# A change to a kernel

A Trainium2 kernel in Tile for eight cores. Each change is traced through the code before it is run; then its result is given, and at the end why.

## The reference

~~~python
import numpy as np
import jax
import jax.numpy as jnp
def _softmax(x, axis=-1):
    return jax.nn.softmax(x, axis=axis)
def _gelu(x):
    return jax.nn.gelu(x, approximate=True)
def _silu(x):
    return jax.nn.silu(x)
def _sigmoid(x):
    return jax.nn.sigmoid(x)
def _layernorm(x, axis=-1, eps=1e-05):
    m = jnp.mean(x, axis=axis, keepdims=True)
    v = jnp.var(x, axis=axis, keepdims=True)
    return (x - m) / jnp.sqrt(v + eps)
def _scatter_add(tgt, idx, src, axis=0):
    return tgt.at[idx].add(src)
def _segment_sum(src, seg, n):
    return jax.ops.segment_sum(src, seg, n)
kernel_name = 'mk_prb_d1_jaxref_r4_7d77a6'
def setup_float32(seed: int=0):
    np.random.seed(seed)
    _w = jnp.asarray
    def _L0_attn_setup():
        import jax, jax.numpy as jnp
        import numpy as np
        HEADS = 16
        DIM_HEAD = 64
        ROT_DIM = 32
        SCALE = DIM_HEAD ** (-0.5)
        def _rope(x):
            n = x.shape[2]
            inv_freq = 1.0 / 10000.0 ** (jnp.arange(0, ROT_DIM, 2, dtype=jnp.float32) / ROT_DIM)
            ang = jnp.arange(n, dtype=jnp.float32)[:, None] * inv_freq[None, :]
            cos, sin = (jnp.cos(ang), jnp.sin(ang))
            x_rot, x_pass = (x[..., :ROT_DIM], x[..., ROT_DIM:])
            x1 = x_rot[..., 0::2]
            x2 = x_rot[..., 1::2]
            y1 = x1 * cos - x2 * sin
            y2 = x2 * cos + x1 * sin
            y = jnp.stack([y1, y2], axis=-1).reshape(x_rot.shape)
            return jnp.concatenate([y, x_pass], axis=-1)
        key = jax.random.key(0)
        ks = jax.random.split(key, 5)
        b, n, d = (4, 512, 256)
        inner = HEADS * DIM_HEAD
        return {'queries': jax.random.normal(ks[0], (b, n, d), jnp.float32), 'Wq': jax.random.normal(ks[1], (d, inner), jnp.float32) * d ** (-0.5), 'Wkv': jax.random.normal(ks[2], (d, 2 * inner), jnp.float32) * d ** (-0.5), 'Wout': jax.random.normal(ks[3], (inner, d), jnp.float32) * inner ** (-0.5), 'bout': jnp.zeros((d,), jnp.float32)}
    _L0_attn_in = _L0_attn_setup()
    def _L0_ffn_setup():
        import jax, jax.numpy as jnp
        import numpy as np
        BLOCK = 16
        _GRID = jnp.array([0.0, 0.5, 1.0, 1.5, 2.0, 3.0, 4.0, 6.0], dtype=jnp.float32)
        _MID = jnp.array([0.25, 0.75, 1.25, 1.75, 2.5, 3.5, 5.0], dtype=jnp.float32)
        def fp4_quant_dequant(x):
            shape = x.shape
            xb = x.reshape(shape[:-1] + (shape[-1] // BLOCK, BLOCK))
            scale = jnp.max(jnp.abs(xb), axis=-1, keepdims=True) / 6.0
            scale = jnp.maximum(scale, jnp.float32(1e-12))
            xn = xb / scale
            idx = jnp.searchsorted(_MID, jnp.abs(xn))
            q = _GRID[idx] * jnp.sign(xn) * scale
            return q.reshape(shape)
        def fp4_linear(x, w):
            xq = fp4_quant_dequant(x)
            wq = fp4_quant_dequant(w)
            return jnp.einsum('bsk,nk->bsn', xq, wq)
        key = jax.random.key(0)
        k1, k2, k3, k4 = jax.random.split(key, 4)
        H, I = (256, 704)
        x = jax.random.normal(k1, (4, 1024, H), dtype=jnp.float32)
        w_gate = jax.random.normal(k2, (I, H), dtype=jnp.float32) * 0.02
        w_up = jax.random.normal(k3, (I, H), dtype=jnp.float32) * 0.02
        w_down = jax.random.normal(k4, (H, I), dtype=jnp.float32) * 0.02
        return {'x': x, 'w_gate': w_gate, 'w_up': w_up, 'w_down': w_down}
    _L0_ffn_in = _L0_ffn_setup()
    _d = {'L0_attn_queries': _L0_attn_in['queries'], 'L0_attn_Wq': _L0_attn_in['Wq'], 'L0_attn_Wkv': _L0_attn_in['Wkv'], 'L0_attn_Wout': _L0_attn_in['Wout'], 'L0_attn_bout': _L0_attn_in['bout'], 'L0_ffn_w_gate': _L0_ffn_in['w_gate'], 'L0_ffn_w_up': _L0_ffn_in['w_up'], 'L0_ffn_w_down': _L0_ffn_in['w_down']}
    _x0 = _d['L0_attn_queries']
    _d['L0_attn_queries'] = jax.random.normal(jax.random.fold_in(jax.random.key(0), 1), (4, 1024, 256), dtype=_x0.dtype)
    del _x0
    return _d
def reference_float32(L0_attn_queries, L0_attn_Wq, L0_attn_Wkv, L0_attn_Wout, L0_attn_bout, L0_ffn_w_gate, L0_ffn_w_up, L0_ffn_w_down):
    def _L0_attn_ref(queries, Wq, Wkv, Wout, bout):
        import jax, jax.numpy as jnp
        import numpy as np
        HEADS = 16
        DIM_HEAD = 64
        ROT_DIM = 32
        SCALE = DIM_HEAD ** (-0.5)
        def _rope(x):
            n = x.shape[2]
            inv_freq = 1.0 / 10000.0 ** (jnp.arange(0, ROT_DIM, 2, dtype=jnp.float32) / ROT_DIM)
            ang = jnp.arange(n, dtype=jnp.float32)[:, None] * inv_freq[None, :]
            cos, sin = (jnp.cos(ang), jnp.sin(ang))
            x_rot, x_pass = (x[..., :ROT_DIM], x[..., ROT_DIM:])
            x1 = x_rot[..., 0::2]
            x2 = x_rot[..., 1::2]
            y1 = x1 * cos - x2 * sin
            y2 = x2 * cos + x1 * sin
            y = jnp.stack([y1, y2], axis=-1).reshape(x_rot.shape)
            return jnp.concatenate([y, x_pass], axis=-1)
        b, n, _ = queries.shape
        q = queries @ Wq
        kv = queries @ Wkv
        k, v = jnp.split(kv, 2, axis=-1)
        split_heads = lambda t: t.reshape(b, n, HEADS, DIM_HEAD).transpose(0, 2, 1, 3)
        q, k, v = (split_heads(q), split_heads(k), split_heads(v))
        q, k = (_rope(q), _rope(k))
        sim = jnp.einsum('bhid,bhjd->bhij', q, k) * SCALE
        attn = jax.nn.softmax(sim, axis=-1)
        out = jnp.einsum('bhij,bhjd->bhid', attn, v)
        out = out.transpose(0, 2, 1, 3).reshape(b, n, HEADS * DIM_HEAD)
        return out @ Wout + bout
    def _L0_ffn_ref(x, w_gate, w_up, w_down):
        import jax, jax.numpy as jnp
        import numpy as np
        BLOCK = 16
        _GRID = jnp.array([0.0, 0.5, 1.0, 1.5, 2.0, 3.0, 4.0, 6.0], dtype=jnp.float32)
        _MID = jnp.array([0.25, 0.75, 1.25, 1.75, 2.5, 3.5, 5.0], dtype=jnp.float32)
        def fp4_quant_dequant(x):
            shape = x.shape
            xb = x.reshape(shape[:-1] + (shape[-1] // BLOCK, BLOCK))
            scale = jnp.max(jnp.abs(xb), axis=-1, keepdims=True) / 6.0
            scale = jnp.maximum(scale, jnp.float32(1e-12))
            xn = xb / scale
            idx = jnp.searchsorted(_MID, jnp.abs(xn))
            q = _GRID[idx] * jnp.sign(xn) * scale
            return q.reshape(shape)
        def fp4_linear(x, w):
            xq = fp4_quant_dequant(x)
            wq = fp4_quant_dequant(w)
            return jnp.einsum('bsk,nk->bsn', xq, wq)
        gate = fp4_linear(x, w_gate)
        y = fp4_linear(x, w_up)
        h = jax.nn.silu(gate) * y
        return fp4_linear(h, w_down)
    x = L0_attn_queries
    xn = _layernorm(x, axis=-1)
    x = x + _L0_attn_ref(xn, L0_attn_Wq, L0_attn_Wkv, L0_attn_Wout, L0_attn_bout) + _L0_ffn_ref(xn, L0_ffn_w_gate, L0_ffn_w_up, L0_ffn_w_down)
    return x
_drawn_inputs = setup_float32
def setup_float32(seed=0):
    import zlib
    import numpy as np
    out = dict(_drawn_inputs(seed))
    spreads = {'L0_attn_bout': (0.0, 0.1)}
    factors = {}
    for name, (base, spread) in spreads.items():
        noise = np.random.default_rng([zlib.crc32(name.encode()), seed]).standard_normal(out[name].shape)
        drawn = base * np.exp(spread * noise) if base else spread * noise
        out[name] = jnp.asarray(drawn.astype(out[name].dtype))
    for name, factor in factors.items():
        out[name] = (out[name] * factor).astype(out[name].dtype)
    return out
def setup_inputs():
    return {k: jnp.asarray(v).astype(jnp.bfloat16) for k, v in setup_float32(0).items()}
def reference(**inputs):
    out = reference_float32(**{k: v.astype(jnp.float32) for k, v in inputs.items()})
    return jax.tree.map(lambda v: v.astype(jnp.bfloat16), out)
~~~

## The kernel

This version passes the check below.

~~~python
import numpy as np
from concourse import bass, mybir
from concourse.libnrt import (
    PhysicalAddress,
    get_dma_mask_from_physical,
    logical_to_physical_core_id,
)
from concourse.masks import make_identity
BF = mybir.dt.bfloat16
F32 = mybir.dt.float32
ALU = mybir.AluOpType
ACT = mybir.ActivationFunctionType
AX = mybir.AxisListType
ENG = mybir.EngineType
NTOK = 1024
HALF = 512
NP = 4
NKT = 8
RN22 = float(2.0**22)
TIE = float(1.0 - 2.0**-22)
def input_shard_spec():
    return {
        "L0_attn_queries": (("core_a", "core_b"), None, None),
        "L0_ffn_w_gate": (("core_a", "core_b", "hbm"), None),
        "L0_ffn_w_up": (("core_a", "core_b", "hbm"), None),
        "L0_ffn_w_down": (("core_a", "core_b", "hbm"), None),
    }
def _rope_tables():
    inv = 1.0 / 10000.0 ** (np.arange(0, 32, 2, dtype=np.float32) / np.float32(32))
    ang = np.arange(NTOK, dtype=np.float32)[:, None] * inv[None, :].astype(np.float32)
    cos, sin = np.cos(ang).astype(np.float32), np.sin(ang).astype(np.float32)
    c = np.ones((64, NTOK), np.float32)
    s = np.zeros((64, NTOK), np.float32)
    c[0:32:2], c[1:32:2] = cos.T, cos.T
    s[0:32:2], s[1:32:2] = -sin.T, sin.T
    tab = np.stack([np.concatenate([c, c]), np.concatenate([s, s])], axis=1)
    return np.concatenate([tab, tab[:, :, :HALF]], axis=2)
def kernel(tc, ins, outs):
    nc = tc.nc
    x_in = ins["L0_attn_queries"]
    wq_in, wkv_in = ins["L0_attn_Wq"], ins["L0_attn_Wkv"]
    wo_in, bo_in = ins["L0_attn_Wout"], ins["L0_attn_bout"]
    wg_in, wu_in, wd_in = ins["L0_ffn_w_gate"], ins["L0_ffn_w_up"], ins["L0_ffn_w_down"]
    out = outs[0]
    groups = [list(range(8))]
    import ml_dtypes
    table = nc.inline_tensor(_rope_tables().astype(ml_dtypes.bfloat16), name="rope_table")
    hh = nc.partition_id() % 2
    oth = 1 - hh
    from contextlib import ExitStack
    with ExitStack() as es:
        const = es.enter_context(tc.sbuf_pool(name="const", bufs=1))
        small = es.enter_context(tc.sbuf_pool(name="small", bufs=4))
        rope = es.enter_context(tc.sbuf_pool(name="rope", bufs=3))
        ptp = es.enter_context(tc.sbuf_pool(name="pt", bufs=2))
        ffn = es.enter_context(tc.sbuf_pool(name="ffn", bufs=2))
        dram = es.enter_context(tc.tile_pool(name="dram", bufs=1, space=bass.MemoryType.DRAM))
        psS = es.enter_context(tc.psum_pool(name="psS", bufs=3))
        psM = es.enter_context(tc.psum_pool(name="psM", bufs=2))
        xt = const.tile([128, 8, 256], BF, name="xt")
        for blk, sel in ((0, oth), (1, hh)):
            nc.sync.dma_start(
                out=xt[:, blk * 4 : blk * 4 + 4, :],
                in_=x_in[0, bass.ds(sel * HALF, HALF), :].rearrange("(t p) d -> p t d", p=128),
            )
        wq = const.tile([128, 2, 512], BF, name="wq")
        wk = const.tile([128, 2, 512], BF, name="wk")
        wv = const.tile([128, 2, 512], BF, name="wv")
        nc.scalar.dma_start(out=wk[:], in_=wkv_in[:, bass.ds(hh * 512, 512)].rearrange("(c p) n -> p c n", p=128))
        nc.scalar.dma_start(out=wq[:], in_=wq_in[:, bass.ds(hh * 512, 512)].rearrange("(c p) n -> p c n", p=128))
        tab = const.tile([128, 2, NTOK], BF, name="tab")
        nc.sync.dma_start(out=tab[:], in_=table[:, :, bass.ds(oth * HALF, NTOK)])
        nc.scalar.dma_start(out=wv[:], in_=wkv_in[:, bass.ds(hh * 512 + 1024, 512)].rearrange("(c p) n -> p c n", p=128))
        wf = const.tile([128, 3, 176], BF, name="wf")
        for i, w in enumerate((wg_in, wu_in, wd_in)):
            nc.sync.dma_start(out=wf[:, i, :], in_=w[:, :].flatten().rearrange("(p f) -> p f", p=128))
        bo = const.tile([128, 256], BF, name="bo")
        nc.sync.dma_start(out=bo[:], in_=bo_in[None, :].broadcast_to((128, 256)))
        wo = const.tile([128, 2, 4, 256], BF, name="wo")
        nc.sync.dma_start(out=wo[:, 0], in_=wo_in[bass.ds(hh * 512, 512), :].rearrange("(c p) n -> p c n", p=128))
        nc.sync.dma_start(out=wo[:, 1], in_=wo_in[bass.ds(oth * 512, 512), :].rearrange("(c p) n -> p c n", p=128))
        ident = const.tile([128, 128], BF, name="ident")
        make_identity(nc, ident[:])
        st = const.tile([128, 8, 6], F32, name="st")
        mv = const.tile([128, 8, 2], F32, name="mv")
        rstd = const.tile([128, 8], F32, name="rstd")
        xn = const.tile([128, 8, 256], BF, name="xn")
        xnf = const.tile([128, 4, 256], F32, name="xnf")
        xnT = const.tile([128, 2, NTOK], BF, name="xnT")
        for b in range(2):
            bs = slice(b * 4, b * 4 + 4)
            for t in range(b * 4, b * 4 + 4):
                nc.vector.bn_stats(out=st[:, t, :], in_=xt[:, t, :])
                nc.vector.bn_aggr(out=mv[:, t, :], in_=st[:, t, :])
            sd = small.tile([128, 4], F32, name="sd")
            nc.vector.tensor_scalar(out=sd[:], in0=mv[:, bs, 1], scalar1=1e-5, scalar2=None, op0=ALU.add)
            nc.scalar.activation(out=sd[:], in_=sd[:], func=ACT.Sqrt)
            nc.vector.reciprocal(out=rstd[:, bs], in_=sd[:])
            for t in range(b * 4, b * 4 + 4):
                nc.vector.tensor_scalar(
                    out=xn[:, t, :], in0=xt[:, t, :], scalar1=mv[:, t, 0:1], scalar2=rstd[:, t : t + 1],
                    op0=ALU.subtract, op1=ALU.mult,
                )
            for tp in range(2):
                ps = psM.tile([128, 2, 2, 128], BF, name="m", tag="m")
                for i in range(2):
                    t = b * 4 + tp * 2 + i
                    for c in range(2):
                        nc.tensor.transpose(out=ps[:, c, i, :], in_=xn[:, t, c * 128 : c * 128 + 128], identity=ident[:])
                t0 = (b * 4 + tp * 2) * 128
                nc.scalar.copy(out=xnT[:, :, t0 : t0 + 256], in_=ps[:].rearrange("p c i q -> p c (i q)"))
        def quant(src, dst, n, sp, eng):
            nb = n // 16
            P = src.shape[0]
            am = sp.tile([P, nb], F32, name="q_am")
            nc.vector.tensor_reduce(out=am[:], in_=src.rearrange("p (b k) -> p b k", k=16), axis=AX.X, op=ALU.max, apply_absolute_value=True)
            sc = sp.tile([P, nb], F32, name="q_sc")
            nc.vector.tensor_scalar(out=sc[:], in0=am[:], scalar1=1.0 / 6.0, scalar2=1e-12, op0=ALU.mult, op1=ALU.max)
            rs = sp.tile([P, nb], F32, name="q_rs")
            nc.vector.reciprocal(out=rs[:], in_=sc[:])
            v = sp.tile([P, n], F32, name="q_v")
            v3 = v[:].rearrange("p (b k) -> p b k", k=16)
            nc.vector.scalar_tensor_tensor(
                out=v3, in0=src.rearrange("p (b k) -> p b k", k=16), scalar=TIE,
                in1=rs[:].unsqueeze(2).broadcast_to((P, nb, 16)), op0=ALU.mult, op1=ALU.mult,
            )
            cc = sp.tile([P, n], F32, name="q_c")
            nc.vector.tensor_scalar(
                out=cc[:].bitcast(mybir.dt.int32), in0=v[:].bitcast(mybir.dt.int32), scalar1=0x7FFFFFFF, scalar2=None,
                op0=ALU.bitwise_and,
            )
            nc.vector.tensor_scalar(out=cc[:], in0=cc[:], scalar1=1.0, scalar2=RN22, op0=ALU.max, op1=ALU.mult)
            t = sp.tile([P, n], F32, name="q_t")
            eng.tensor_tensor(out=t[:], in0=v[:], in1=cc[:], op=ALU.add)
            q = v
            eng.tensor_tensor(out=q[:], in0=t[:], in1=cc[:], op=ALU.subtract)
            nc.vector.tensor_tensor(
                out=dst.rearrange("p (b k) -> p b k", k=16), in0=q[:].rearrange("p (b k) -> p b k", k=16),
                in1=sc[:].unsqueeze(2).broadcast_to((P, nb, 16)), op=ALU.mult,
            )
        wqd = const.tile([128, 528], BF, name="wqd")
        quant(wf[:].rearrange("p a b -> p (a b)"), wqd[:], 528, ffn, nc.gpsimd)
        wdr = dram.tile([3, 22528], BF, name="wdr")
        nc.sync.dma_start(out=wdr[:, :].rearrange("a (p f) -> p a f", p=128), in_=wqd[:].rearrange("p (a f) -> p a f", a=3))
        wrow = const.tile([88, 2, 256], BF, name="wrow")
        nc.sync.dma_start(out=wrow[:], in_=wdr[0:2, :].rearrange("a (p f) -> p a f", p=88))
        wdrow = const.tile([32, 768], BF, name="wdrow")
        nc.gpsimd.memset(wdrow[:, 704:768], 0.0)
        nc.sync.dma_start(out=wdrow[:, 0:704], in_=wdr[2, :].rearrange("(p f) -> p f", p=32))
        wmine = const.tile([128, 544], BF, name="wmine")
        wall = const.tile([128, 8, 544], BF, name="wall")
        def job_wT():
            ps = psM.tile([128, 1024], BF, name="m", tag="m")
            for i in range(2):
                for c in range(2):
                    o = (i * 2 + c) * 88
                    nc.tensor.transpose(out=ps[:, o : o + 88], in_=wrow[:, i, c * 128 : c * 128 + 128], identity=ident[0:88, 0:88])
            for c in range(6):
                o = 352 + c * 32
                nc.tensor.transpose(out=ps[:, o : o + 32], in_=wdrow[:, c * 128 : c * 128 + 128], identity=ident[0:32, 0:32])
            nc.vector.tensor_copy(out=wmine[:], in_=ps[:, 0:544])
            with tc.collective(replica_groups=groups, shared_outs=[wall[:]], sems=1) as cc:
                (recv,) = cc.sems
                inc = cc.remote_dma_broadcast_einops(wall[:], wmine[:], remote_sem=recv, repeat="R p f -> S p R f")
                cc.wait_inc(recv, inc, acquire=[wall[:]])
        QT = const.tile([128, NP, NTOK], BF, name="QT")
        KT = const.tile([128, NP, NTOK], BF, name="KT")
        V = const.tile([128, NKT, 8, 65], BF, name="V")
        nc.gpsimd.memset(V[:, :, :, 64:65], 1.0)
        wqs = const.tile([128, 2, 512], BF, name="wqs")
        wks = const.tile([128, 2, 512], BF, name="wks")
        for w, ws in ((wk, wks), (wq, wqs)):
            wv_ = w[:].rearrange("p c (n two) -> p c n two", two=2)
            ws_ = ws[:].rearrange("p c (n two) -> p c n two", two=2)
            for j in range(2):
                nc.gpsimd.tensor_copy(out=ws_[:, :, :, j], in_=wv_[:, :, :, 1 - j])
        def job_qk(w, ws, dst, p, qb):
            sl = slice(qb * 512, qb * 512 + 512)
            ps0 = psM.tile([128, 512], F32, name="m", tag="m")
            for c in range(2):
                nc.tensor.matmul(ps0[:], lhsT=w[:, c, p * 128 : p * 128 + 128], rhs=xnT[:, c, sl], start=c == 0, stop=c == 1)
            t1 = rope.tile([128, 512], BF, name="t1")
            nc.vector.tensor_tensor(out=t1[:], in0=ps0[:], in1=tab[:, 0, sl], op=ALU.mult)
            ps1 = psM.tile([128, 512], F32, name="m", tag="m")
            for c in range(2):
                nc.tensor.matmul(ps1[:], lhsT=ws[:, c, p * 128 : p * 128 + 128], rhs=xnT[:, c, sl], start=c == 0, stop=c == 1)
            t2 = rope.tile([128, 512], BF, name="t2")
            nc.vector.tensor_tensor(out=t2[:], in0=ps1[:], in1=tab[:, 1, sl], op=ALU.mult)
            nc.gpsimd.tensor_tensor(out=dst[:, p, sl], in0=t1[:], in1=t2[:], op=ALU.add)
        def job_v(kt):
            ps = psM.tile([128, 512], F32, name="m", tag="m")
            for c in range(2):
                nc.tensor.matmul(ps[:], lhsT=xnT[:, c, kt * 128 : kt * 128 + 128], rhs=wv[:, c, :], start=c == 0, stop=c == 1)
            nc.scalar.copy(out=V[:, kt, :, 0:64], in_=ps[:].rearrange("p (h d) -> p h d", d=64))
        OT = [const.tile([128, NP, 512], BF, name=f"OT{q}") for q in range(2)]
        OR = const.tile([128, NP, 512], BF, name="OR")
        PT = {}
        def emit_s(p, qb, kt):
            if kt == 0:
                PT[p, qb] = ptp.tile([128, NKT, 2, 512], BF, name="PT")
            s = psS.tile([128, 2, 512], F32, name="s")
            for h in range(2):
                r = slice(h * 64, h * 64 + 64)
                nc.tensor.matmul(
                    s[:, h, :], lhsT=KT[r, p, kt * 128 : kt * 128 + 128], rhs=QT[r, p, qb * 512 : qb * 512 + 512],
                    start=True, stop=True, tile_position=(h * 64, 0),
                )
            return s
        def emit_exp(p, qb, kt, s):
            nc.scalar.activation(out=PT[p, qb][:, kt], in_=s[:], func=ACT.Exp, scale=0.125)
        On = {}
        def job_pv(p, qb, h):
            pt = PT[p, qb]
            if h == 0:
                On[p, qb] = small.tile([128, 4, 128], BF, name="On")
            ps = psM.tile([128, 4, 65], F32, name="m", tag="m")
            for qt in range(4):
                for kt in range(NKT):
                    nc.tensor.matmul(
                        ps[:, qt, :], lhsT=pt[:, kt, h, qt * 128 : qt * 128 + 128], rhs=V[:, kt, 2 * p + h, :],
                        start=kt == 0, stop=kt == NKT - 1,
                    )
            rec = small.tile([128, 4], F32, name="rec")
            nc.vector.reciprocal(out=rec[:], in_=ps[:, :, 64])
            nc.vector.tensor_tensor(
                out=On[p, qb][:, :, h * 64 : h * 64 + 64], in0=ps[:, :, 0:64],
                in1=rec[:].unsqueeze(2).broadcast_to((128, 4, 64)), op=ALU.mult,
            )
        def job_ot(p, qb):
            ps = psM.tile([128, 512], BF, name="m", tag="m")
            for qt in range(4):
                nc.tensor.transpose(out=ps[:, qt * 128 : qt * 128 + 128], in_=On[p, qb][:, qt, :], identity=ident[:])
            nc.scalar.copy(out=OT[qb][:, p, :], in_=ps[:])
        def job_exchange():
            with tc.collective(replica_groups=groups, shared_outs=[OR[:]], sems=2) as cc:
                recv, passed = cc.sems
                met = cc.remote_sem_update_broadcast(passed).ins
                for arm in tc.SwitchCoreId([ENG.Pool], n=512):
                    rank = arm.logical % 8
                    lp = arm.logical - rank + (rank ^ 1)
                    pd = logical_to_physical_core_id(lp, arm.node_id_4, trn_type="TRN2")
                    mask = get_dma_mask_from_physical(arm.pa.phys, pd)
                    pa = PhysicalAddress.from_phys(pd)
                    cc.remote_dma_fused([
                        bass.RemoteDMATransfer(
                            dma_engine_mask=mask, srcs=[OT[0][:]],
                            dsts=[bass.Dst(OR[:], rid=pa.rid, pnc=pa.pnc, write_sem=recv.sem)],
                            alu_op=bass.HOSTGEN_ALU_COPY,
                        )
                    ])
                cc.wait_inc(recv, 16, acquire=[OR[:]])
                cc.wait_inc(passed, met.remote_sem_inc(), acquire=[OR[:]])
        xq = const.tile([128, 4, 256], BF, name="xq")
        xqT = const.tile([128, 2, 512], BF, name="xqT")
        acc = const.tile([128, 4, 256], F32, name="acc")
        def job_xq(tp):
            for t in (tp * 2, tp * 2 + 1):
                nc.vector.tensor_scalar(
                    out=xnf[:, t, :], in0=xt[:, 4 + t, :], scalar1=mv[:, 4 + t, 0:1], scalar2=rstd[:, 4 + t : 5 + t],
                    op0=ALU.subtract, op1=ALU.mult,
                )
                nc.gpsimd.tensor_tensor(out=acc[:, t, :], in0=xt[:, 4 + t, :], in1=bo[:], op=ALU.add)
            quant(xnf[:, tp * 2 : tp * 2 + 2, :].rearrange("p t d -> p (t d)"),
                  xq[:, tp * 2 : tp * 2 + 2, :].rearrange("p t d -> p (t d)"), 512, ffn, nc.gpsimd)
        def job_xqT(tp):
            ps = psM.tile([128, 2, 2, 128], BF, name="m", tag="m")
            for i in range(2):
                for c in range(2):
                    nc.tensor.transpose(out=ps[:, c, i, :], in_=xq[:, tp * 2 + i, c * 128 : c * 128 + 128], identity=ident[:])
            nc.vector.tensor_copy(out=xqT[:, :, tp * 256 : tp * 256 + 256], in_=ps[:].rearrange("p c i q -> p c (i q)"))
        hq = [const.tile([128, 768], BF, name=f"hq{t}") for t in range(4)]
        for t in range(4):
            nc.gpsimd.memset(hq[t][:, 704:768], 0.0)
        hT = const.tile([128, 4, 6, 128], BF, name="hT")
        hf = {}
        def job_gu(t, j):
            if j == 0:
                hf[t] = ffn.tile([128, 704], F32, name="hf")
            pg = psM.tile([128, 352], F32, name="m", tag="m")
            for c in range(2):
                nc.tensor.matmul(pg[:], lhsT=xqT[:, c, t * 128 : t * 128 + 128], rhs=wall[:, j * 4 : j * 4 + 4, c * 88 : c * 88 + 88], start=c == 0, stop=c == 1)
            th = ffn.tile([128, 352], F32, name="th")
            nc.scalar.activation(out=th[:], in_=pg[:], func=ACT.Tanh, scale=0.5)
            ha = ffn.tile([128, 352], F32, name="ha")
            nc.vector.scalar_tensor_tensor(out=ha[:], in0=th[:], scalar=1.0, in1=pg[:], op0=ALU.add, op1=ALU.mult)
            pu = psM.tile([128, 352], F32, name="m", tag="m")
            for c in range(2):
                nc.tensor.matmul(pu[:], lhsT=xqT[:, c, t * 128 : t * 128 + 128], rhs=wall[:, j * 4 : j * 4 + 4, 176 + c * 88 : 264 + c * 88], start=c == 0, stop=c == 1)
            nc.vector.scalar_tensor_tensor(out=hf[t][:, j * 352 : j * 352 + 352], in0=ha[:], scalar=0.5, in1=pu[:], op0=ALU.mult, op1=ALU.mult)
        def job_hq(t):
            quant(hf[t][:], hq[t][:, 0:704], 704, ffn, nc.gpsimd)
        def job_hT(t):
            ps = psM.tile([128, 6, 128], BF, name="m", tag="m")
            for c in range(6):
                nc.tensor.transpose(out=ps[:, c, :], in_=hq[t][:, c * 128 : c * 128 + 128], identity=ident[:])
            nc.vector.tensor_copy(out=hT[:, t], in_=ps[:])
        def job_down(t):
            ps = psM.tile([128, 256], F32, name="m", tag="m")
            for c in range(6):
                nc.tensor.matmul(ps[:], lhsT=hT[:, t, c, :], rhs=wall[:, :, 352 + c * 32 : 384 + c * 32], start=c == 0, stop=c == 5)
            nc.vector.tensor_tensor(out=acc[:, t, :], in0=ps[:], in1=acc[:, t, :], op=ALU.add)
        fin = const.tile([128, 4, 256], BF, name="fin")
        def job_out(t):
            ps = psM.tile([128, 256], F32, name="m", tag="m")
            k = 0
            for o, src in ((1, OR), (0, OT[1])):
                for p in range(NP):
                    nc.tensor.matmul(ps[:], lhsT=src[:, p, t * 128 : t * 128 + 128], rhs=wo[:, o, p, :], start=k == 0, stop=k == 7)
                    k += 1
            nc.vector.tensor_tensor(out=fin[:, t, :], in0=ps[:], in1=acc[:, t, :], op=ALU.add)
        job_qk(wk, wks, KT, 0, 0)
        job_qk(wq, wqs, QT, 0, 0)
        job_qk(wk, wks, KT, 0, 1)
        fill = []
        add = lambda cost, fn, *a: fill.append((cost, lambda: fn(*a)))
        blocks = [(p, qb) for qb in range(2) for p in range(NP)]
        plan = {i: [] for i in range(9)}
        put = lambda i, cost, fn, *a: plan[i].append((cost, lambda: fn(*a)))
        for kt in range(8):
            put(0, 0.55, job_v, kt)
        for i, (p, qb) in enumerate(blocks):
            if i > 0:
                for h in range(2):
                    put(i, 1.2, job_pv, *blocks[i - 1], h)
            if i + 1 < len(blocks):
                np_, nq = blocks[i + 1]
                if nq == 0:
                    put(i, 1.05, job_qk, wk, wks, KT, np_, 0)
                    put(i, 1.05, job_qk, wk, wks, KT, np_, 1)
                put(i, 1.05, job_qk, wq, wqs, QT, np_, nq)
            if i > 0:
                put(i, 0.3, job_ot, *blocks[i - 1])
            if i == 0:
                put(0, 0.6, job_wT)
                put(0, 0.0, job_xq, 0)
                put(0, 0.0, job_xq, 1)
            if i == 2:
                put(2, 0.3, job_xqT, 0)
                put(2, 0.3, job_xqT, 1)
            if i in (3, 4, 5, 6):
                t = i - 3
                put(i, 0.8, job_gu, t, 0)
                put(i, 0.8, job_gu, t, 1)
                put(i, 0.0, job_hq, t)
            if i in (4, 5, 6, 7):
                t = i - 4
                put(i, 0.5, job_hT, t)
                put(i, 0.8, job_down, t)
            if i == 4:
                put(4, 0.0, job_exchange)
        with tc.manual_schedule(engines={ENG.PE}):
            for i, (p, qb) in enumerate(blocks):
                jobs = plan[i]
                tot = sum(c for c, _ in jobs)
                done = 0.0
                k = 0
                for b in range(4):
                    u = [(kt, emit_s(p, qb, kt)) for kt in (2 * b, 2 * b + 1)]
                    for kt, s in u:
                        emit_exp(p, qb, kt, s)
                    while k < len(jobs) and (b == 3 or done < tot * (b + 1) / 4 - 1e-6):
                        done += jobs[k][0]
                        jobs[k][1]()
                        k += 1
            for h in range(2):
                job_pv(NP - 1, 1, h)
            job_ot(NP - 1, 1)
            for t in range(4):
                job_out(t)
        every = const.tile([128, 8, 4, 256], BF, name="every")
        with tc.collective(replica_groups=groups, shared_outs=[every[:]], sems=1) as cc:
            (recv,) = cc.sems
            inc = cc.remote_dma_broadcast_einops(
                every[:].rearrange("p r t d -> p r (t d)"), fin[:].rearrange("p t d -> p (t d)"),
                remote_sem=recv, repeat="R p f -> S p R f")
            cc.wait_inc(recv, inc, acquire=[every[:]])
        o = out[:, :, :].rearrange("b (h t p) d -> p (b h) t d", h=2, p=128)
        for r in range(8):
            eng = nc.sync if r % 2 else nc.scalar
            eng.dma_start(out=o[:, r], in_=every[:, r])
~~~

## The check

Each version is built for the chip and then run in the instruction-level simulator with its race detector on. The run must end, and the outputs must be finite and agree with the reference within bounds. A version can fail by a data race, a semaphore race, a deadlock, NaN or inf, wrong values, a read of memory that it has not written, or a refusal by the build. The simulator fills memory that was never written with NaN and refuses most reads of bytes that still belong to an earlier tile. Tile gives a tile its slot at its first write; tiles of one tag take their slots in the order in which the code first writes them, while other ready work may be reordered; a deadlock over slots is found when the kernel is built.

## Change 1, to the kernel above

~~~diff
--- before.py
+++ after.py
@@ -18,6 +18,8 @@
 NKT = 8
 RN22 = float(2.0**22)
 TIE = float(1.0 - 2.0**-22)
+GUARD_MID = float(127 << 23)
+GUARD_DEV = float(96 << 23)
 def input_shard_spec():
     return {
         "L0_attn_queries": (("core_a", "core_b"), None, None),
@@ -192,8 +194,11 @@
             for c in range(2):
                 nc.tensor.matmul(ps[:], lhsT=xnT[:, c, kt * 128 : kt * 128 + 128], rhs=wv[:, c, :], start=c == 0, stop=c == 1)
             nc.scalar.copy(out=V[:, kt, :, 0:64], in_=ps[:].rearrange("p (h d) -> p h d", d=64))
-        OT = [const.tile([128, NP, 512], BF, name=f"OT{q}") for q in range(2)]
-        OR = const.tile([128, NP, 512], BF, name="OR")
+        OTX = [const.tile([128, NP * 512 + 64], BF, name=f"OT{q}") for q in range(2)]
+        ORX = const.tile([128, NP * 512 + 64], BF, name="OR")
+        split = lambda t: t[:, 0 : NP * 512].rearrange("p (a q) -> p a q", a=NP)
+        recs = lambda t: t[:, NP * 512 : NP * 512 + 64].bitcast(F32)
+        OT, OR = [split(t) for t in OTX], split(ORX)
         PT = {}
         def emit_s(p, qb, kt):
             if kt == 0:
@@ -220,11 +225,11 @@
                         ps[:, qt, :], lhsT=pt[:, kt, h, qt * 128 : qt * 128 + 128], rhs=V[:, kt, 2 * p + h, :],
                         start=kt == 0, stop=kt == NKT - 1,
                     )
-            rec = small.tile([128, 4], F32, name="rec")
-            nc.vector.reciprocal(out=rec[:], in_=ps[:, :, 64])
+            rec = recs(OTX[qb])[:, (2 * p + h) * 4 : (2 * p + h) * 4 + 4]
+            nc.vector.reciprocal(out=rec, in_=ps[:, :, 64])
             nc.vector.tensor_tensor(
                 out=On[p, qb][:, :, h * 64 : h * 64 + 64], in0=ps[:, :, 0:64],
-                in1=rec[:].unsqueeze(2).broadcast_to((128, 4, 64)), op=ALU.mult,
+                in1=rec.unsqueeze(2).broadcast_to((128, 4, 64)), op=ALU.mult,
             )
         def job_ot(p, qb):
             ps = psM.tile([128, 512], BF, name="m", tag="m")
@@ -232,7 +237,7 @@
                 nc.tensor.transpose(out=ps[:, qt * 128 : qt * 128 + 128], in_=On[p, qb][:, qt, :], identity=ident[:])
             nc.scalar.copy(out=OT[qb][:, p, :], in_=ps[:])
         def job_exchange():
-            with tc.collective(replica_groups=groups, shared_outs=[OR[:]], sems=2) as cc:
+            with tc.collective(replica_groups=groups, shared_outs=[ORX[:]], sems=2) as cc:
                 recv, passed = cc.sems
                 met = cc.remote_sem_update_broadcast(passed).ins
                 for arm in tc.SwitchCoreId([ENG.Pool], n=512):
@@ -243,13 +248,13 @@
                     pa = PhysicalAddress.from_phys(pd)
                     cc.remote_dma_fused([
                         bass.RemoteDMATransfer(
-                            dma_engine_mask=mask, srcs=[OT[0][:]],
-                            dsts=[bass.Dst(OR[:], rid=pa.rid, pnc=pa.pnc, write_sem=recv.sem)],
+                            dma_engine_mask=mask, srcs=[OTX[0][:]],
+                            dsts=[bass.Dst(ORX[:], rid=pa.rid, pnc=pa.pnc, write_sem=recv.sem)],
                             alu_op=bass.HOSTGEN_ALU_COPY,
                         )
                     ])
-                cc.wait_inc(recv, 16, acquire=[OR[:]])
-                cc.wait_inc(passed, met.remote_sem_inc(), acquire=[OR[:]])
+                cc.wait_inc(recv, 16, acquire=[ORX[:]])
+                cc.wait_inc(passed, met.remote_sem_inc(), acquire=[ORX[:]])
         xq = const.tile([128, 4, 256], BF, name="xq")
         xqT = const.tile([128, 2, 512], BF, name="xqT")
         acc = const.tile([128, 4, 256], F32, name="acc")
@@ -367,6 +372,91 @@
             job_ot(NP - 1, 1)
             for t in range(4):
                 job_out(t)
+        ones = const.tile([128, 1], BF, name="ones")
+        nc.gpsimd.memset(ones[:], 1.0)
+        dev = const.tile([128, 2, 32], F32, name="dev")
+        for i, t in enumerate((ORX, OTX[1])):
+            nc.vector.tensor_scalar(
+                out=dev[:, i, :], in0=recs(t).bitcast(mybir.dt.int32), scalar1=GUARD_MID, scalar2=None, op0=ALU.subtract,
+            )
+        big = const.tile([128, 1], F32, name="big")
+        nc.vector.tensor_reduce(out=big[:], in_=dev[:].rearrange("p a b -> p (a b)"), axis=AX.X, op=ALU.max, apply_absolute_value=True)
+        bad = const.tile([128, 1], BF, name="bad")
+        nc.vector.tensor_scalar(out=bad[:], in0=big[:], scalar1=GUARD_DEV, scalar2=None, op0=ALU.is_gt)
+        psb = psM.tile([1, 1], F32, name="m", tag="m")
+        nc.tensor.matmul(psb[:], lhsT=bad[:], rhs=ones[:], start=True, stop=True)
+        cnt = const.tile([1, 1], mybir.dt.int32, name="cnt")
+        nc.vector.tensor_copy(out=cnt[:], in_=psb[:])
+        unsafe = nc.values_load(cnt[0:1, 0:1], min_val=0, max_val=128)
+        def slow_pair(p):
+            cols = bass.ds(p * 128, 128)
+            w3 = [small.tile([128, 2, 128], BF, name=f"w3{i}") for i in range(3)]
+            for i, src in enumerate((wq_in[:, cols], wkv_in[:, cols], wkv_in[:, bass.ds(p * 128 + 1024, 128)])):
+                nc.sync.dma_start(out=w3[i][:], in_=src.rearrange("(c p) n -> p c n", p=128))
+            wo3 = small.tile([128, 256], BF, name="wo3")
+            nc.sync.dma_start(out=wo3[:], in_=wo_in[cols, :])
+            for i, dst, halves in ((0, QT, (1,)), (1, KT, (0, 1))):
+                ws = small.tile([128, 2, 128], BF, name="ws")
+                a, b_ = (t[:].rearrange("p c (n two) -> p c n two", two=2) for t in (w3[i], ws))
+                for j in range(2):
+                    nc.vector.tensor_copy(out=b_[:, :, :, j], in_=a[:, :, :, 1 - j])
+                for hf_ in halves:
+                    sl = slice(hf_ * 512, hf_ * 512 + 512)
+                    tt = []
+                    for k, w in enumerate((w3[i], ws)):
+                        ps = psM.tile([128, 512], F32, name="m", tag="m")
+                        for c in range(2):
+                            nc.tensor.matmul(ps[:], lhsT=w[:, c, :], rhs=xnT[:, c, sl], start=c == 0, stop=c == 1)
+                        tt.append(rope.tile([128, 512], BF, name=f"t{k + 1}"))
+                        nc.vector.tensor_tensor(out=tt[k][:], in0=ps[:], in1=tab[:, k, sl], op=ALU.mult)
+                    nc.vector.tensor_tensor(out=dst[:, 0, sl], in0=tt[0][:], in1=tt[1][:], op=ALU.add)
+            for g in range(2):
+                ps = psM.tile([128, 4, 128], F32, name="m", tag="m")
+                for k in range(4):
+                    kt = g * 4 + k
+                    for c in range(2):
+                        nc.tensor.matmul(ps[:, k, :], lhsT=xnT[:, c, kt * 128 : kt * 128 + 128], rhs=w3[2][:, c, :], start=c == 0, stop=c == 1)
+                nc.vector.tensor_copy(
+                    out=V[:, g * 4 : g * 4 + 4, 0:2, 0:64], in_=ps[:].rearrange("p k (h d) -> p k h d", d=64)
+                )
+            for t in range(4):
+                on = small.tile([128, 128], BF, name="on3")
+                for h in range(2):
+                    r = slice(h * 64, h * 64 + 64)
+                    s = psS.tile([128, 2, 512], F32, name="s")
+                    for k in range(2):
+                        nc.tensor.matmul(
+                            s[:, k, :], lhsT=QT[r, 0, 512 + t * 128 : 640 + t * 128], rhs=KT[r, 0, k * 512 : k * 512 + 512],
+                            start=True, stop=True, tile_position=(h * 64, 0),
+                        )
+                    mx = small.tile([128, 1], F32, name="mx")
+                    nc.vector.tensor_reduce(out=mx[:], in_=s[:].rearrange("p a b -> p (a b)"), axis=AX.X, op=ALU.max)
+                    nc.vector.tensor_scalar(out=mx[:], in0=mx[:], scalar1=-0.125, scalar2=None, op0=ALU.mult)
+                    pt = ptp.tile([128, NKT, 2, 512], BF, name="PT")
+                    pr = pt[:, 0, :, :].rearrange("p a b -> p (a b)")
+                    nc.scalar.activation(out=pr, in_=s[:].rearrange("p a b -> p (a b)"), func=ACT.Exp, scale=0.125, bias=mx[:])
+                    ps = psM.tile([128, 1024], BF, name="m", tag="m")
+                    for kt in range(NKT):
+                        nc.tensor.transpose(out=ps[:, kt * 128 : kt * 128 + 128], in_=pr[:, kt * 128 : kt * 128 + 128], identity=ident[:])
+                    pq = pt[:, 1, :, :].rearrange("p a b -> p (a b)")
+                    nc.vector.tensor_copy(out=pq, in_=ps[:])
+                    po = psM.tile([128, 65], F32, name="m", tag="m")
+                    for kt in range(NKT):
+                        nc.tensor.matmul(po[:], lhsT=pq[:, kt * 128 : kt * 128 + 128], rhs=V[:, kt, h, :], start=kt == 0, stop=kt == NKT - 1)
+                    rc = small.tile([128, 1], F32, name="rc")
+                    nc.vector.reciprocal(out=rc[:], in_=po[:, 64:65])
+                    nc.vector.tensor_scalar(out=on[:, r], in0=po[:, 0:64], scalar1=rc[:], scalar2=None, op0=ALU.mult)
+                ps = psM.tile([128, 128], BF, name="m", tag="m")
+                nc.tensor.transpose(out=ps[:], in_=on[:], identity=ident[:])
+                ot = small.tile([128, 128], BF, name="ot3")
+                nc.vector.tensor_copy(out=ot[:], in_=ps[:])
+                pf = psM.tile([128, 256], F32, name="m", tag="m")
+                nc.tensor.matmul(pf[:], lhsT=ot[:], rhs=wo3[:], start=True, stop=True)
+                nc.vector.tensor_tensor(out=acc[:, t, :], in0=pf[:], in1=acc[:, t, :], op=ALU.add)
+        with tc.If(unsafe > 0):
+            with tc.For_i(0, 2 * NP, 1) as p:
+                slow_pair(p)
+            nc.vector.tensor_copy(out=fin[:], in_=acc[:])
         every = const.tile([128, 8, 4, 256], BF, name="every")
         with tc.collective(replica_groups=groups, shared_outs=[every[:]], sems=1) as cc:
             (recv,) = cc.sems
~~~

### Trace

1. Hunks in order.
 - Constants: GUARD_MID = 127<<23 and GUARD_DEV = 96<<23, as floats.
 - `OT`/`OR` become views of `OTX`/`ORX`, [128, 2112] BF each, with a 64-element tail seen as 32 F32.
 - `job_pv`: `rec` moves from `small` into the tail of `OTX[qb]`.
 - `job_exchange`: the source, destination and acquire now cover the wide tiles; `recv` and `passed` are unchanged.
 - After `job_out`: `ones`, `dev`, `big`, `bad`, `psb` (tag "m"), `cnt`, `unsafe`; `slow_pair` with `small`, `rope`, "PT", "s" and "m" tiles; `tc.If` around `tc.For_i(0, 8, 1)`, then a copy of `acc` to `fin`.

2. Tail addressing. `t[:, 2048:2112].bitcast(F32)` starts at byte 4096 of a 4224-byte row. 4096 is a multiple of 4, and 2112 BF elements make 1056 whole words. The index is (2p+h)*4: p=0,h=0 gives 0..3; p=1,h=1 gives 12..15; p=3,h=1 gives 28..31. Eight heads times four query tiles fill exactly 32 words with no overlap. The matrix views stop at element 2047, so `nc.scalar.copy(out=OT[qb][:, p, :] ...)` and the reciprocals write disjoint bytes.

3. Could the normalisation read `rec` too early? `nc.vector.reciprocal(out=rec, ...)` and the multiply both name bytes of `OTX[qb]` through the tile, so the dependency is tracked as before. The Trainium skill warns that a same-engine read-after-write on the Vector engine needs a wait; Tile inserts it because the accesses go through the tile's own access patterns. in1 has shape (128,4,64) after broadcast. The multiply has one PSUM tensor input, which is legal.

4. Exchange: is every byte of `OTX[0]` written before the remote read? Matrix p=3 and tail words 24..31 come from `job_pv(3,0,0)`, `job_pv(3,0,1)` and `job_ot(3,0)`, all in plan[4]. `put(4, 0.0, job_exchange)` is the last entry there. Blocks 0..2 were emitted in trips 1..3. So all 2112 elements have a writer earlier in code order, and `srcs=[OTX[0][:]]` depends on them. Both sides have the same row of 4224 bytes. `recv` waits for 16 from one transfer; its value counts completions rather than bytes. `passed` keeps its wait. After the acquire on `ORX[:]`, both the `OR` view and `recs(ORX)` lie within the shared output. No later write touches `OTX[0]`: blocks 4..7 have qb=1.

5. Guard operands. `dev[:, i, :]` is [128,32] F32; in0 is int32 words from SBUF, converted to fp32 by the engine. Integers near 1e9 lose low bits (the skill gives exactness only below 2^24), which amounts to some 64 units against a threshold of 805306368. Row 0 reads `ORX`, written by the peer; row 1 reads `OTX[1]`, whose last tail words come from the final `job_pv(3,1,h)`. Both precede the reads. `big` reduces 64 values in F32. `bad` is 0 or 1, exact in BF.

6. Does the guard fire on this data? Layer-normed inputs with weights of scale 1/16 give q and k near unit variance, so scores times 0.125 are of order 1. Row sums of 1024 exponentials are in the low thousands; the reciprocal has an exponent field near 116. Deviation is about 11<<23, far below 96<<23. For the guard to fire, the sum would have to reach about 2^96 or fall below 2^-96. So `bad` is 0 everywhere and the count is 0.

7. Count. The matmul has lhsT [128,1] and rhs [128,1], giving a [1,1] F32 output with start and stop set. `psb` takes an "m" slot. `cnt` is an int32 copy of 0.0, fully written before `values_load`, and 0 lies within [0,128]. The branch is not taken on any core, and the final collective lies outside the If, so no core skips a signal.

8. The body must still build. PSUM: psS is 3×2 banks and psM is 2×1, eight in all, unchanged. The V-projection tile [128,4,128] F32 is 2048 bytes, one bank; its four groups run one after another, each finished before the next start clears bits. The [128,1024] BF transpose output is 2048 bytes. Row tiles for h=0 and h=1 write different `s` tiles, and a tile in a reused slot waits for the old tile's last use, so two row tiles are never in one bank at the same time.

9. Slots in the loop body, first trip: q projection takes "m" for k=0, consumed by the multiply, then k=1. In the t loop, ps, po, ps and pf each have their reader before two more are needed. "PT" uses one slot per (t,h), eight over two buffers, each read last by the `po` matmuls before recycling. `on3` lives over one t with four buffers; `w30..w32`, `wo3` and `ws` are at most two per tag per trip. No ring closes. The last trip, p=7, reads columns 896..1023 and 1920..2047 and rows 896..1023, all in bounds. `acc` and `fin` have writers already.

10. Body operands: the `V` copy is [128,4,2,64] on both sides. `QT[r,0,...]` has 64 partitions with tile_position (h*64,0), matching its start. Exp's bias is a [128,1] F32 tile. All transpose outputs are BF.

11. Space, in bytes per partition with 32-byte rounding. Passing code: const 126240 (of which `every` 16384, `wall` 8704, `V` 8320, `QT`+`KT` 16384), small 4352, rope 6144, pt 32768, ffn 29312; sum 198816. Const grows by 384 for tails, 256 for `dev`, and 4×32 for `ones`, `big`, `bad`, `cnt`: 768. Small loses `rec` (128) and gains w3 6144, wo3 2048, ws 2048, on3 1024, ot3 1024, mx and rc 256: 12544. New total 212000, against about 208 KiB. It fits with about 800 bytes left. The skill gives that limit as approximate, so a hidden reservation would matter, but no printed line shows one.

12. Control flow: `For_i` inside `tc.If` is scheduled as one unit. The loop barrier runs on every engine of a core, and every engine decides from the same loaded `cnt`, so engines cannot diverge. The printed lines do not show `values_load` or the If internals.

13. Weighing: numerics on the taken path are unchanged. The riskiest new access is the guard's read of `recs(ORX)`; it is closed by `cc.wait_inc(recv, 16, acquire=[ORX[:]])` over a fully written source. The remaining doubt is a build refusal from the margin of about 800 bytes or the nested control flow. The forecast is a pass.

Verdict before the run: it passes the check (chance of passing: 70 in 100).

### Result

The version produced NaN or inf.

~~~text
concourse.bass_interp.WorkerFailure: Worker process crashed during simulation: 1 (exit code 1), 2 (exit code 1), 3 (exit code 1), 4 (exit code 1), 5 (exit code 1), 6 (exit code 1), 7 (exit code 1), 8 (exit code 1)
Worker 1 raised bass_rust.NonfiniteError: OT0_246 has 10 nan elements, 0.003699100378787879%
(The other workers' errors are in this exception's `raised`, and on stderr.)
~~~

## Trying a fix

`OT0_246` is the tile `OTX[0]`. It holds 128 x 2112 = 270336 BF elements, and 10 of these are the printed 0.003699 percent, so it was read whole and as BF. The only such read is `srcs=[OTX[0][:]]` in `job_exchange`. Its 64-element tail holds 32 F32 reciprocals written through `recs`. Read as BF, each low half is mantissa bits that can spell exponent 255 with a nonzero fraction, a NaN: 254 of 65536 patterns, so 4096 words predict about 16. The numbers are finite; declaring the wide tiles BF set it off. The other workers' messages are not printed. The repair must give the transfer an element type finite over both parts. F32 does: each matrix word takes its exponent from a finite BF. Changing the declarations of `OTX` and `ORX` covers source, destination and views alike.

~~~diff
--- before.py
+++ after.py
@@ -195,8 +195,8 @@
                 nc.tensor.matmul(ps[:], lhsT=xnT[:, c, kt * 128 : kt * 128 + 128], rhs=wv[:, c, :], start=c == 0, stop=c == 1)
             nc.scalar.copy(out=V[:, kt, :, 0:64], in_=ps[:].rearrange("p (h d) -> p h d", d=64))
-        OTX = [const.tile([128, NP * 512 + 64], BF, name=f"OT{q}") for q in range(2)]
-        ORX = const.tile([128, NP * 512 + 64], BF, name="OR")
-        split = lambda t: t[:, 0 : NP * 512].rearrange("p (a q) -> p a q", a=NP)
-        recs = lambda t: t[:, NP * 512 : NP * 512 + 64].bitcast(F32)
+        OTX = [const.tile([128, NP * 256 + 32], F32, name=f"OT{q}") for q in range(2)]
+        ORX = const.tile([128, NP * 256 + 32], F32, name="OR")
+        split = lambda t: t[:, 0 : NP * 256].bitcast(BF).rearrange("p (a q) -> p a q", a=NP)
+        recs = lambda t: t[:, NP * 256 : NP * 256 + 32]
         OT, OR = [split(t) for t in OTX], split(ORX)
         PT = {}
~~~

Rows stay 1056 x 4 = 4224 bytes, so space and byte ranges are unchanged. The exchange now reads 1024 words of finite BF pairs and 32 finite reciprocals, none with exponent 255. Matmuls and copies still see BF through `split`. The new risk is the bitcast from F32 to BF and a four-byte remote transfer. The guard, `values_load` and the untaken branch come after the exchange and may hide a second fault. A pass is likelier than not. Chance of passing: 80 in 100.

The patched version passed the check.

The run confirms that typing the same bytes as F32 satisfies the check. It does not show whether the tile's dtype or the send's is tested, since both changed. The printed percentage does count 270336 elements, the whole tile as BF, but that the send is what raised the error is inferred: the message names no instruction. The patch keeps the whole change and gives up nothing, but it only quiets the check; the program moves the same bytes as before. The patched version was not run on a chip. By the arithmetic of step 6 the guard's branch is not taken, so the pass shows only that its body builds.

## Why change 1 failed

The rule, which the message and the passing run bear out, is that the simulator tests values in the dtype under which they are sent, not the one in which a later line will read them. Before the change `rec` had its own F32 tile in `small`, and the exchanged `OT[0]` held only BF values written as BF.

On a chip the copy would move the same bytes, which the guard reads as int32, so only the checker objects (not run).

The trace in hindsight. The gap is in step 4. What it states about writers and waits holds, but it only asked whether "every byte of `OTX[0]`" was "written before the remote read", and closed once each had a writer. It never asked what those bytes mean in the dtype of `srcs=[OTX[0][:]]`. Step 1 had noted the tail as F32, and step 2 tested only its alignment, bounds and overlap. The check also counts NaN on the way, not only in outputs.

Step 13 named the read of `recs(ORX)` as riskiest and closed it by ordering and full writing; that settles synchronisation, not the value test on the sent tile. The space sum in step 11 recounts correctly to 212000 bytes, and the run got past the build, so the feared refusal did not occur. The guard arithmetic in steps 5 and 6 also holds.

To carry over. When a change packs words of one type into a tile of another, check every later access that takes those bytes in the tile's own float type, a whole-tile send included. Here the low halves of F32 words are arbitrary bfloat16 patterns, and this simulator reports the ones that are NaN.
